# A change to a kernel

A Trainium2 kernel in raw Bass for eight cores. Each change is traced through the code before it is run; then its result is given, and at the end why.

## The inputs

From the reference program:

~~~python
kernel_name = 'mk_perceiver_d1_seqx_r2_5f099f'
~~~

The reference program's inputs, by name, type and shape, before any split over the cores:

~~~text
x: float32 [32, 64, 512]
ctx_512: float32 [32, 512, 256]
L0_xattn_Wq: float32 [512, 512]
L0_xattn_bq: float32 [512]
L0_xattn_Wk: float32 [256, 512]
L0_xattn_bk: float32 [512]
L0_xattn_Wv: float32 [256, 512]
L0_xattn_bv: float32 [512]
L0_attn_Wq: float32 [512, 512]
L0_attn_bq: float32 [512]
L0_attn_gq: float32 [512]
L0_attn_betaq: float32 [512]
L0_attn_Wk: float32 [512, 512]
L0_attn_bk: float32 [512]
L0_attn_gk: float32 [512]
L0_attn_betak: float32 [512]
L0_attn_Wv: float32 [512, 512]
L0_attn_bv: float32 [512]
L0_attn_gv: float32 [512]
L0_attn_betav: float32 [512]
L0_attn_Wfq: float32 [512, 512]
L0_attn_bfq: float32 [512]
L0_attn_Wfk: float32 [512, 512]
L0_attn_bfk: float32 [512]
L0_attn_ga: float32 [512]
L0_attn_ba: float32 [512]
L0_attn_W1: float32 [512, 2048]
L0_attn_b1: float32 [2048]
L0_attn_W2: float32 [2048, 512]
L0_attn_b2: float32 [512]
L0_ffn_gate_w: float32 [512, 8]
L0_ffn_experts: float32 [8, 512, 512]
~~~

## The kernel

This version passes the check below. Parts that the changes do not touch are left out, as marked.

~~~python
import concourse.bass as bass
from concourse import mybir
from contextlib import ExitStack
CORES = 8
B, NQ, D = 32, 64, 512
BC = B // CORES
NK, KD = 512, 256
H, DH = 16, 32
MLP = 2048
E, SLOTS = 8, 8
P = 128
TOK = BC * NQ
T = TOK // P
BPT = P // NQ
DC, CC, KC = D // P, KD // P, NK // P
# ... lines 16 to 22 left out
UNIT = 1024
STAGES, RING = 8, 8
LAG = 3
U_XQ, U_XK, U_XV, U_Q, U_K, U_V, U_FQ, U_FK, U_MLP = 0, 2, 3, 4, 6, 8, 10, 12, 14
# ... lines 27 to 35 left out
U_EXP = U_MLP + 2 * MLP_UNITS
GATHERED = 5
DENSE = E - GATHERED
U_GATHERED = U_EXP + 2 * DENSE
# ... lines 40 to 49 left out
for _name, _width in [("ident", P), ("block_mask", KVW), ("off_batch", TOK), ("head_of_row", H), ("row_to_feature", P),
# ... lines 51 to 57 left out
COLS = ["x_bq", "x_bk", "bfq", "bfk"]
# ... lines 59 to 63 left out
LOADED = list(range(U_FQ)) + [U_FK, U_FK + 1, U_FQ, U_FQ + 1] + list(range(U_MLP, U_GATHERED))
SPLIT = [u for u in LOADED if u not in NATIVE]
RINGED = [u for u in SPLIT if u not in BORROWED]
FINISHED = list(range(U_FQ)) + [U_FQ, U_FQ + 1, U_FK, U_FK + 1] + list(range(U_MLP, U_GATHERED))
# ... lines 68 to 76 left out
def splittable(done):
    if done < U_W1[EARLY]:
        return max(STAGES + done, STAGES + U_FK + 1)
    return max(u for u in range(U_GATHERED) if all(freed_by(v) <= done for v in SPLIT if v <= u))
def split_upto(u):
    return SPLIT[:SPLIT.index(u) + 1]
def stage_slot(n):
    return n % STAGES
def in_stage(u):
    return stage_slot(SPLIT.index(u))
def second_half(j):
    return stage_slot(len(SPLIT) + j)
def build(nc, d, out):
# ... lines 90 to 95 left out
    AX = mybir.AxisListType.X
    PARTS = ((0, 0), (0, 1), (1, 0))
    ctx = ExitStack()
    with ctx:
        def sb(name, shape, dt=fp32):
            return ctx.enter_context(nc.sbuf_tensor(name, shape, dt))
        def sem(name):
            return ctx.enter_context(nc.semaphore(name))
# ... lines 104 to 108 left out
        col = {n: cols[:, i * DC:(i + 1) * DC] for i, n in enumerate(COLS)}
# ... lines 110 to 119 left out
        stage = sb("stage", [P, STAGES, UNIT])
        ring = sb("ring", [P, RING, 2, UNIT], f32r)
        xT = sb("xT", [P, 2, DC, TOK], f32r)
        G_SLOTS = 4
        gT = sb("gT", [P, G_SLOTS, 2, 2, TOK], f32r)
        oT = sb("oT", [P, 2, CC, TOK], f32r)
        qT = sb("qT", [P, 2, DC, TOK], f32r)
        kT = sb("kT", [P, 2, DC, TOK], f32r)
        bk_pair = sb("bk_pair", [P, DC, 2], f32r)
# ... lines 129 to 136 left out
        def place(width):
            at[0] += width
            return area[:, at[0] - width:at[0]]
        qn = place(W).rearrange("p (t f) -> p t f", t=T)
        pqT = qn.rearrange("p t f -> p (t f)").rearrange("p (c q) -> p c q", c=DC)
        kv = place(BC * DC * KVW)
        kn = kv[:, 0:W].rearrange("p (t f) -> p t f", t=T)
        kv = kv.rearrange("p (b c w) -> p b c w", b=BC, c=DC)
        sv = place(T * DC * KVW).rearrange("p (t c w) -> p t c w", t=T, c=DC)
        g32 = place(W).rearrange("p (s f q) -> p s f q", s=2, f=2)
        DENSE_PRODUCTS = DENSE * T
        KEPT = DENSE_PRODUCTS - 4
        kept = area[:, 0:KEPT * D].rearrange("p (n f) -> p n f", n=KEPT)
        held = area[:, KEPT * D:KEPT * D + PARTED * UNIT].rearrange("p (j k f) -> p j k f", j=PARTED, k=2)
        tail_at = KEPT * D + PARTED * UNIT
        wonT = area[:, tail_at:tail_at + 2 * T * P].rearrange("p (g t r) -> p g t r", g=2, t=T)
        routedT = area[:, tail_at + 2 * T * P:tail_at + 2 * T * P + DC * T * ROUTED].rearrange("p (k r) -> p k r", k=DC)
        assert tail_at + 2 * T * P + DC * T * ROUTED <= at[0]
        pk = place(W).rearrange("p (t f) -> p t f", t=T)
        y = pk
        on = place(W).rearrange("p (t f) -> p t f", t=T)
        wcode = on[:, 0, 0:T * P].rearrange("p (t s) -> p t s", t=T)
        wgate = on[:, 1, 0:T * P].rearrange("p (t s) -> p t s", t=T)
        lm = place(TOK)
        picks = lm[:, 0:T * P]
        s0kv = place(BC * DC * HC).rearrange("p (b c h) -> p b c h", b=BC, c=DC)
        gates_t = place(P)
        aT = sb("aT", [P, CC * TOK])
        o32 = aT[:, :].rearrange("p (t c) -> p t c", t=T)
# ... lines 166 to 172 stand in the diff
        probe = sb("probe", [P, DC, BC])
        pm = sb("pm", [P, T, DC, DH])
        phi0 = sb("phi0", [P, DC])
        zero_key = sb("zero_key", [P, DC, HC])
        lneg = sb("lneg", [P, T, 2])
        lsm = sb("lsm", [P, T, 4])
        s0in = sb("s0in", [P, T, BPT * DC])
        den = sb("den", [P, T, DC, HC])
        gates = sb("gates", [P, R])
        top_v = sb("top_v", [P, BPT, SLOTS])
        top_i = sb("top_i", [P, BPT, SLOTS], u32)
        top_f = sb("top_f", [P, BS])
        best = sb("best", [P, 2, T])
        spare = probs[:, :, :].rearrange("p t k -> p (t k)")
        chosen = spare[:, 0:T * ROUTED].rearrange("p (t r) -> p t r", t=T)
        won = spare[:, T * ROUTED:T * ROUTED + 2 * T * P].rearrange("p (g t r) -> p g t r", g=2, t=T)
        raw_T = xn.rearrange("p t (c q) -> p t c q", c=DC)
        spare_T = pT[:, :, :, :].rearrange("p t k q -> p (t k q)")
        routed = (spare_T[:, 0:D], spare_T[:, D:D + WIDTH])
        def native(u):
            return (g32.rearrange("p s f q -> p (s f q)"), spare, spare_T)[U_W1.index(u)]
        def half(u, w):
            if u in BORROWED:
                return (qT, kT)[u - U_EXP][:, w].rearrange("p c q -> p (c q)")
            return ring[:, slot_of(u), w, :]
        gate_of = sb("gate_of", [P, R])
        NORMS = ["x", "x1", "q", "k", "v", "o", "y"]
        bn = {n: sb("bn_" + n, [P, T, 6]) for n in NORMS}
        mv = {n: sb("mv_" + n, [P, T, 2]) for n in NORMS}
        var_eps = {n: sb("var_eps_" + n, [P, T]) for n in NORMS}
        rstd = {n: sb("rstd_" + n, [P, T]) for n in NORMS}
        banks = ctx.enter_context(nc.psum_tensor("banks", [P, 8, 512], fp32))
        col_inv = banks[:, 1, 2 * R:3 * R]
        row_sum = banks[:, 1, 3 * R:3 * R + T]
        XT_BANKS = {"x": (2, 3), "x1": (2, 3), "o": (6, 4), "y": (6, 7)}
        XT_NTH = {"x": 0, "x1": 1, "o": 2, "y": 3}
# ... lines 209 to 215 stand in the diff
        FQ_BANKS = (5, 4)
        KV_PAIRS = ((0, 6), (2, 4))
        ND_PAIRS = (0, 2)
        ON_BANKS = (7, 5)
        H1_BANKS = (0, 1, 7, 5)
        EXPERT_BANKS = (4, 5, 6, 7)
        GATHER_BANKS, ROUTED_BANKS, WON_BANK = (0, 2), (3, 0), 1
        SCATTERS = [(0, 0, PIECES), (1, 0, PIECES // 2), (1, PIECES // 2, PIECES)]
        def piece(n):
            return slice(n * WIDTH, (n + 1) * WIDTH)
        def scattered(t, a, b):
            return banks[:, t * PIECES + a:t * PIECES + b, 0:WIDTH]
        def bank(k):
            return banks[:, k, :]
        def two_banks(k):
            return banks[:, k:k + 2, 0:2 * KVW].rearrange("p a (k w) -> p a k w", k=2)
        def split(ap, n):
            return ap.rearrange("p (a b) -> p a b", a=n)
        def bc(ap, n, shape):
            return ap.unsqueeze(n).broadcast_to(shape)
        def chunks(ap):
            return split(ap, 2)
        def logits_of(t):
            b = bank(LOGIT_BANKS[t])
            return b[:, 0:P], b[:, P:P + 1]
        def scores_of(t):
            b = bank(LOGIT_BANKS[t])
            return b[:, 2 * P:2 * P + H], b[:, 3 * P:3 * P + BPT * DC]
        def q_bank(f):
            return bank(XQ_BANKS[f])[:, 0:TOK]
        def tile_cols(t):
            return slice(t * P, (t + 1) * P)
        in_x = [sem(f"in_x{t}") for t in range(T)]
        in_ident, in_const, in_cols, in_rows, in_bias = (
            sem(n) for n in ("in_ident", "in_const", "in_cols", "in_rows", "in_bias"))
# ... lines 251 to 257 stand in the diff
        mv_ready = {n: sem("mv_ready_" + n) for n in NORMS}
        rstd_ready = {n: sem("rstd_ready_" + n) for n in NORMS}
        norm_ready = {n: sem("norm_ready_" + n) for n in NORMS}
        dve_chain, pool_chain = sem("dve_chain"), sem("pool_chain")
        zeroed, idle_ready = sem("zeroed"), sem("idle_ready")
        bias_high, bias_ready, vec_high, vec_pairs = (sem(n) for n in ("bias_high", "bias_ready", "vec_high", "vec_pairs"))
        gs_mm, raw_mm, raw_ready, mean_ready = (sem(n) for n in ("gs_mm", "raw_mm", "raw_ready", "mean_ready"))
        xn_added, res_ready = [sem(f"xn_added{t}") for t in range(T)], sem("res_ready")
        xT_mm, xT_hi, xT_lo = sem("xT_mm"), sem("xT_hi"), sem("xT_lo")
        qT_hi, qT_lo = sem("qT_hi"), sem("qT_lo")
        aT_ready, s0_mm, s0_ready = sem("aT_ready"), sem("s0_mm"), sem("s0_ready")
        sc_mm, abias_ready, probs_ready, rl_ready = (sem(n) for n in ("sc_mm", "abias_ready", "probs_ready", "rl_ready"))
        pT_mm, pT_ready, pv_mm, o_ready = (sem(n) for n in ("pT_mm", "pT_ready", "pv_mm", "o_ready"))
        oT_mm, oT_hi, oT_lo = sem("oT_mm"), sem("oT_hi"), sem("oT_lo")
        x1_ready, x2_ready = sem("x1_ready"), sem("x2_ready")
        QT_mm, QT_hi, QT_lo = sem("QT_mm"), sem("QT_hi"), sem("QT_lo")
        KT_mm, KT_hi, KT_lo = sem("KT_mm"), sem("KT_hi"), sem("KT_lo")
        ones_set, zero_done = sem("ones_set"), sem("zero_done")
        tanh_0, tanh_q, pq_ready = sem("tanh_0"), sem("tanh_q"), sem("pq_ready")
        tanh_k, pk_ready = sem("tanh_k"), sem("pk_ready")
        pm_ready, lg_mm, lm_ready, exp_ready = sem("pm_ready"), sem("lg_mm"), sem("lm_ready"), sem("exp_ready")
        score_ready, ex_mm, a32_ready = sem("score_ready"), sem("ex_mm"), sem("a32_ready")
        kv_mm, kv_block, kv_ready, nd_mm = sem("kv_mm"), sem("kv_block"), sem("kv_ready"), sem("nd_mm")
        g_raw, g_ready = sem("g_raw"), sem("g_ready")
        gl_mm, gates_ready = sem("gl_mm"), sem("gates_ready")
        cs_mm, sink_done, gates_mm, picks_ready, picks_mm = (
            sem(n) for n in ("cs_mm", "sink_done", "gates_mm", "picks_ready", "picks_mm"))
        kept_ready, added, x3_ready, out_done = (sem(n) for n in ("kept_ready", "added", "x3_ready", "out_done"))
        in_gathered = [sem(f"in_gathered{i}") for i in range(2)]
        won_zeroed, chosen_ready, won_ready, won_mm, wonT_ready = (
            sem(n) for n in ("won_zeroed", "chosen_ready", "won_ready", "won_mm", "wonT_ready"))
        gather_mm, routedT_ready, routed_mm, routed_ready, scatter_mm = (
            sem(n) for n in ("gather_mm", "routedT_ready", "routed_mm", "routed_ready", "scatter_mm"))
        def wait_low(eng, u):
# ... lines 292 to 298 stand in the diff
            else:
                eng.wait_ge(in_unit[in_stage(u)], 16 * (SPLIT.index(u) // STAGES + 1))
        NTH = {"x_v": 1, "q": 2, "k": 3, "v": 4, "fk": 5, "w2": 6, "experts": 7}
        LAST_UNIT = {"x_v": U_XV, "q": U_Q + 1, "k": U_K + 1, "v": U_V + 1, "fk": U_FK + 1, "w2": U_EXP - 1}
        def wait_tile(eng, n, t):
            if t == 0:
                eng.wait_ge(tile0_mm, NTH[n])
            else:
                eng.wait_ge(unit_mm, finished(LAST_UNIT[n]))
        def whole(i, j):
            if i == 0:
                return rows[:, 2 * j:2 * j + 2, :] if j < WHOLE else held[:, j - WHOLE]
            return split(stage[:, second_half(j), :], 2)
        def wait_expert(eng, e, t):
            if t == 0:
                eng.wait_ge(tile0_mm, NTH["experts"] + e)
            else:
                eng.wait_ge(unit_mm, U_EXP + 2 * (e + 1))
        def low(eng, u):
            wait_high(eng, u)
            return eng.tensor_tensor(half(u, 1), stage[:, in_stage(u), :], half(u, 0).bitcast(fp32), ALU.subtract)
        block = ctx.enter_context(nc.Block())
        @block.sync
        def _(sp):
            def unit(u):
                if u in NATIVE:
                    if u == U_W1[0]:
                        sp.wait_ge(pT_mm, T)
                        sp.wait_ge(pv_mm, T)
                    sp.dma_start(native(u), d["weights"][u]).then_inc(in_native, 16)
                else:
# ... lines 330 to 332 left out
                    sp.dma_start(stage[:, in_stage(u), :], d["weights"][u]).then_inc(in_unit[in_stage(u)], 16)
# ... lines 334 to 342 left out
            for t in range(T):
                part = slice(t * HALF // T, (t + 1) * HALF // T)
# ... lines 345 to 357 left out
            for j in range(GATHERED):
                sp.dma_start(whole(0, j), d["weights"][U_GATHERED + j].rearrange("p (k f) -> p k f", k=2))\
                    .then_inc(in_gathered[0], 16)
            for j in range(GATHERED):
                wait_low(sp, SPLIT[len(SPLIT) + j - STAGES])
                sp.dma_start(whole(1, j), d["weights"][U_GATHERED + GATHERED + j].rearrange("p (k f) -> p k f", k=2))\
                    .then_inc(in_gathered[1], 16)
            for n, (t, a, b) in enumerate(SCATTERS):
                part = slice(a * WIDTH, b * WIDTH)
                sp.wait_ge(x3_ready, n + 1)
                sp.dma_start(out[t][:, part], res[:, t, part]).then_inc(out_done, 16)
            sp.wait_ge(out_done, 16 * len(SCATTERS))
        @block.gpsimd
        def _(pool):
            count = [0]
            def edge(ins):
                ins.then_inc(pool_chain, 1)
                count[0] += 1
                return count[0]
            def rsqrt(n, t):
                pool.wait_ge(mv_ready[n], t + 1)
                v = edge(pool.tensor_scalar(var_eps[n][:, t:t + 1], mv[n][:, t, 1:2], LN_EPS, None, ALU.add))
                pool.wait_ge(pool_chain, v)
                pool.tensor_tensor(rstd[n][:, t:t + 1], var_eps[n][:, t:t + 1], minus_half[:, :], ALU.pow)\
                    .then_inc(rstd_ready[n], 1)
            done = [0]
            def lows(upto):
                for u in split_upto(upto)[done[0]:]:
                    if u in POOL_UNITS:
                        low(pool, u).then_inc(lo_pool, 1)
                done[0] = len(split_upto(upto))
            def add_norm(t):
                pool.wait_ge(norm_ready["x1"], t + 1)
                pool.tensor_tensor(res[:, t, :], res[:, t, :], xn[:, t, :], ALU.add).then_inc(xn_added[t], 1)
            v = edge(pool.memset(minus_half[:, :], -0.5))
            pool.memset(pm[:, :, :, :], 0.0).then_inc(zeroed, 1)
# ... lines 394 to 399 stand in the diff
            rsqrt("x1", 1)
            pool.wait_ge(pv_mm, T)
            pool.memset(sv[:, :, :, P:KVW], 1.0).then_inc(ones_set, 1)
            def residual(t):
                pool.wait_ge(norm_ready["o"], t + 1)
                pool.wait_ge(xn_added[t], 1)
                pool.tensor_tensor(res[:, t, :], res[:, t, :], on[:, t, :], ALU.add).then_inc(res_ready, 1)
            rsqrt("q", 0)
            lows(8)
            rsqrt("k", 0)
            lows(9)
            rsqrt("q", 1)
            lows(12)
            rsqrt("k", 1)
            lows(10)
            rsqrt("v", 0)
            lows(11)
            rsqrt("v", 1)
            add_norm(1)
            lows(U_W1[3])
            lows(U_W1[3] + 1)
            rsqrt("o", 0)
            lows(U_W1[3] + 3)
            rsqrt("o", 1)
            residual(0)
            residual(1)
            pool.wait_ge(unit_mm, finished(U_W1[EARLY - 1]))
            pool.memset(won, 0.0).then_inc(won_zeroed, 1)
            lows(U_EXP - 1)
            for t in range(T):
                rsqrt("y", t)
        @block.scalar
# ... lines 432 to 438 stand in the diff
                        act.wait_ge(unit_mm, finished(freed_by(u)))
                    act.copy(half(u, 0), stage[:, in_stage(u), :]).then_inc(hi_split, 1)
                done[0] = max(done[0], len(upto))
            def high_halves(dst, t, bk, mm, nth, ready):
                act.wait_ge(mm, nth)
                for i in range(2):
                    act.copy(dst[:, 0, 2 * i:2 * i + 2, tile_cols(t)], split(bank(bk), DC)[:, 2 * i:2 * i + 2, :])\
# ... lines 446 to 457 stand in the diff
                    f = 2 * u + o
                    act.activation(qT[:, 0, f, :], q_bank(f), ACT.Identity,
                                   bias=col["x_bq"][:, f:f + 1]).then_inc(qT_hi, 1)
            act.activation(phi0[:, :], col["bfk"], ACT.Tanh).then_inc(tanh_0, 1)
            act.wait_ge(unit_mm, U_XK + 1)
            act.copy(aT, banks[:, XK_BANKS, 0:TOK]).then_inc(aT_ready, 1)
            def cross_probs(t):
                act.wait_ge(abias_ready, t + 1)
                act.activation(probs[:, t, :], bank(6 + t), ACT.Exp, bias=abias[:, t:t + 1],
                               accum_out=lsum[:, t:t + 1]).then_inc(probs_ready, 1)
            def probs_copy(t):
                act.wait_ge(pT_mm, t + 1)
                act.copy(pT[:, t], split(bank(2 + t), KC)).then_inc(pT_ready, 1)
            def attended_copy(t):
                act.wait_ge(pv_mm, t + 1)
                act.wait_ge(rl_ready, t + 1)
                act.activation(o32[:, t, :], bank(t)[:, 0:KD], ACT.Copy, scale=rl[:, t:t + 1]).then_inc(o_ready, 1)
            def attended_high(t):
                act.wait_ge(oT_mm, t + 1)
                act.copy(oT[:, 0, :, tile_cols(t)], split(bank(2 + t)[:, 0:CC * P], CC)).then_inc(oT_hi, 1)
            highs(3)
            cross_probs(0)
            act.wait_ge(in_const, 16)
            act.copy(ones_r[:, :], c["ones"])
            probs_copy(0)
            cross_probs(1)
            act.wait_ge(in_bias, 16 * QUADS)
            for i in range(2):
                act.activation(bias[:, i * D:(i + 1) * D], bias_raw[:, i * D:(i + 1) * D], ACT.Copy, scale=c["bias_sign"])\
# ... lines 487 to 490 left out
            highs(6)
# ... lines 492 to 494 left out
            highs(8)
            norm_high("x1", 1)
            highs(9)
            def queries_high(t):
                high_halves(qT, t, QT_BANKS[t], QT_mm, t + 1, QT_hi)
# ... lines 500 to 509 left out
            def query_features(u):
                act.wait_ge(unit_mm, finished(U_FQ + u))
                halves = chunks(bank(FQ_BANKS[u]))
                for o in range(2):
                    f = 2 * u + o
                    ins = act.activation(halves[:, o, :], halves[:, o, :], ACT.Tanh, bias=col["bfq"][:, f:f + 1])
# ... lines 516 to 529 left out
            highs(12)
            keys_high(0)
            highs(13)
            queries_high(1)
            highs(11)
# ... lines 535 to 537 left out
            highs(U_W1[3])
# ... lines 539 to 541 left out
            highs(U_W1[3] + 1)
            query_features(1)
            highs(U_W1[3] + 2)
# ... lines 545 to 548 left out
            highs(U_W1[3] + 4)
            attended_T(1)
            norm_high("o", 1)
            highs(STAGES + U_FK + 1)
            for u in range(MLP_UNITS):
# ... lines 554 to 556 left out
                for o in range(2):
                    f = 2 * u + o
                    ins = act.activation(g32[:, u % 2, o, :], bank(H1_BANKS[u % 4])[:, o * TOK:(o + 1) * TOK], ACT.Gelu,
                                         bias=b1c[:, f:f + 1])
                ins.then_inc(g_raw, 1)
                highs(splittable(U_W1[u] - (u < EARLY)))
# ... lines 563 to 566 left out
            highs(U_GATHERED - 1)
# ... lines 568 to 585 left out
        def _(dve):
            count = [0]
            def edge(ins):
                ins.then_inc(dve_chain, 1)
                count[0] += 1
                return count[0]
            def after(v):
                dve.wait_ge(dve_chain, v)
            done = [0]
            def lows(upto):
                upto = split_upto(min(upto, U_GATHERED - 1))
                for u in upto[done[0]:]:
                    if u not in POOL_UNITS:
                        low(dve, u).then_inc(lo_dve, 1)
                done[0] = max(done[0], len(upto))
            def stats(n, t, ap):
                after(edge(dve.bn_stats(bn[n][:, t, :], ap)))
                dve.bn_aggr(mv[n][:, t, :], bn[n][:, t, :]).then_inc(mv_ready[n], 1)
            def norm(n, t, out_, in_):
                dve.wait_ge(rstd_ready[n], t + 1)
                dve.tensor_scalar(out_, in_, mv[n][:, t, 0:1], rstd[n][:, t:t + 1], ALU.subtract, ALU.mult)\
                    .then_inc(norm_ready[n], 1)
            def like(vector, ap):
                return split(vector, DC) if len(ap.shape) == 3 else vector
            def centre(n, t, out_, in_, gain):
                dve.wait_ge(mv_ready[n], t + 1)
                return edge(dve.scalar_tensor_tensor(out_, in_, mv[n][:, t, 0:1], like(row[gain], in_), ALU.subtract, ALU.mult))
            def scale(n, t, out_, in_, shift, centred):
                after(centred)
                dve.wait_ge(rstd_ready[n], t + 1)
                dve.scalar_tensor_tensor(out_, in_, rstd[n][:, t:t + 1], like(row[shift], in_), ALU.mult, ALU.add)\
                    .then_inc(norm_ready[n], 1)
            def low_halves(dst, t, bk, hi, nth, ready):
                dve.wait_ge(hi, 2 * nth + 2)
                for i in range(2):
                    dve.tensor_tensor(dst[:, 1, 2 * i:2 * i + 2, tile_cols(t)], split(bank(bk), DC)[:, 2 * i:2 * i + 2, :],
                                      dst[:, 0, 2 * i:2 * i + 2, tile_cols(t)].bitcast(fp32), ALU.subtract)\
                        .then_inc(ready, 1)
            def norm_low(n, t):
                low_halves(xT, t, XT_BANKS[n][t], xT_hi, XT_NTH[n] * T + t, xT_lo)
            dve.memset(idle[:, :], 0.0).then_inc(idle_ready, 1)
            for t in range(T):
                dve.wait_ge(in_x[t], 16)
# ... lines 629 to 654 stand in the diff
            dve.wait_ge(in_const, 16)
            dve.wait_ge(tanh_0, 1)
            after(edge(dve.tensor_scalar(phi0[:, :], phi0[:, :], 1.0, None, ALU.add)))
            zk_done = edge(dve.tensor_tensor(zero_key[:, :, :], bc(phi0[:, :], 2, [P, DC, HC]),
                                             bc(c["block_mask"][:, P:KVW], 1, [P, DC, HC]), ALU.mult))
            def attended_low(t):
                dve.wait_ge(oT_hi, t + 1)
                dve.tensor_tensor(oT[:, 1, :, tile_cols(t)], split(bank(2 + t)[:, 0:CC * P], CC),
                                  oT[:, 0, :, tile_cols(t)].bitcast(fp32), ALU.subtract).then_inc(oT_lo, 1)
            for i in range(2):
                dve.wait_ge(bias_high, i + 1)
                part = slice(i * D, (i + 1) * D)
                dve.scalar_tensor_tensor(bias[:, part], bias_raw[:, part], c["bias_low"], bias[:, part].bitcast(fp32),
                                         ALU.mult, ALU.add).then_inc(bias_ready, 1)
                if i == 0:
                    attended_low(0)
            wait_tile(dve, "x_v", 0)
            stats("x1", 0, bank(4))
            norm("x1", 0, xn[:, 0, :], bank(4))
            attended_low(1)
            dve.wait_ge(norm_ready["x1"], 1)
            dve.tensor_tensor(res[:, 0, :], bank(4), xn[:, 0, :], ALU.add).then_inc(xn_added[0], 1)
            norm_low("x1", 0)
            wait_tile(dve, "x_v", 1)
            dve.tensor_tensor(res[:, 1, :], bank(5), res[:, 1, :], ALU.add).then_inc(x1_ready, 1)
            dve.wait_ge(x1_ready, 1)
            stats("x1", 1, res[:, 1, :])
            norm("x1", 1, xn[:, 1, :], res[:, 1, :])
            lows(7)
# ... lines 684 to 696 left out
            def queries_low(t):
                low_halves(qT, t, QT_BANKS[t], QT_hi, t, QT_lo)
            def keys_low(t):
                low_halves(kT, t, KT_BANKS[t], KT_hi, t, KT_lo)
            def probes(t):
                pairs = slice(t * BPT, (t + 1) * BPT)
                dve.wait_ge(QT_mm, t + 1)
                v = edge(dve.tensor_reduce(probe[:, :, pairs], bank(QT_BANKS[t]).rearrange("p (c b q) -> p c b q", c=DC, b=BPT),
                                           AX, ALU.add))
                dve.wait_ge(zeroed, 1)
                after(v)
# ... lines 708 to 711 left out
            def probe_max(t):
                lw, _ = logits_of(t)
                dve.wait_ge(lg_mm, t + 1)
                after(edge(dve.tensor_tensor(lw, lw, c["off_batch"][:, tile_cols(t)], ALU.add)))
                after(edge(dve.tensor_reduce(lneg[:, t, 0:1], lw, AX, ALU.max)))
                dve.tensor_scalar(lneg[:, t, 1:2], lneg[:, t, 0:1], 0.0, -1.0, ALU.max, ALU.mult).then_inc(lm_ready, 1)
            def probe_scores(t):
                lw, s0_exp = logits_of(t)
                dve.wait_ge(exp_ready, t + 1)
                after(edge(dve.tensor_tensor(lsm[:, t, 2:3], lsm[:, t, 0:1], s0_exp, ALU.add)))
                after(edge(dve.reciprocal(lsm[:, t, 3:4], lsm[:, t, 2:3])))
                dve.tensor_scalar(lm[:, tile_cols(t)], lw, lsm[:, t, 3:4], None, ALU.mult)
                mine = slice(t * BPT * DC, (t + 1) * BPT * DC)
                dve.scalar_tensor_tensor(s0in[:, t, :], s0_exp.broadcast_to([P, BPT * DC]), lsm[:, t, 3:4],
                                         c["row_is_bc"][:, mine], ALU.mult, ALU.mult).then_inc(score_ready, 1)
            def weighted_keys(t):
                score, by_batch = scores_of(t)
                dve.wait_ge(ex_mm, t + 1)
                after(zk_done)
                s0_done = edge(dve.tensor_tensor(
# ... lines 732 to 735 left out
                dve.scalar_tensor_tensor(by_head, by_head, 1.0, bc(score, 2, [P, H, DH]), ALU.add, ALU.mult).then_inc(pk_ready, 1)
                return s0_done
            def blocks(t, s0_done):
                dve.wait_ge(kv_mm, t + 1)
                after(s0_done)
                for bt in range(BPT):
# ... lines 742 to 746 left out
                    after(edge(dve.tensor_tensor(sums, sums, s0kv[:, t * BPT + bt].rearrange("p (a k) h -> p a k h", a=2), ALU.add)))
# ... lines 748 to 753 left out
            def inverses(t):
                dve.wait_ge(nd_mm, t + 1)
                after(edge(dve.tensor_scalar(den[:, t, :, :].rearrange("p (a k) h -> p a k h", a=2),
                                             products(t)[:, :, :, P:KVW], DEN_EPS, None, ALU.add)))
                return edge(dve.reciprocal(den[:, t, :, :], den[:, t, :, :]))
            def attended(t):
                after(inverses(t))
                for a in range(2):
                    v = edge(dve.tensor_tensor(
# ... lines 763 to 765 left out
                after(v)
# ... lines 767 to 782 left out
            lows(13)
# ... lines 784 to 805 left out
            lows(STAGES + U_FK + 1)
            for u in range(MLP_UNITS):
# ... lines 808 to 810 left out
                after(edge(dve.tensor_copy(gT[:, u % G_SLOTS, 0], g32[:, u % 2])))
                dve.tensor_tensor(gT[:, u % G_SLOTS, 1], g32[:, u % 2], gT[:, u % G_SLOTS, 0].bitcast(fp32), ALU.subtract)\
                    .then_inc(g_ready, 1)
                lows(splittable(U_W1[u] - (u < EARLY)))
            def x2(t):
                wait_tile(dve, "w2", t)
                dve.wait_ge(res_ready, t + 1)
                dve.tensor_tensor(res[:, t, :], bank(2 + t), res[:, t, :], ALU.add).then_inc(x2_ready, 1)
# ... lines 819 to 826 left out
            def gate_values(t):
                dve.wait_ge(mean_ready, t + 1)
                dve.wait_ge(gl_mm, t + 1)
                return edge(dve.scalar_tensor_tensor(gates[:, t * E:(t + 1) * E], bank(GATE_BANK)[:, t * E:(t + 1) * E],
                                                     rstd["y"][:, t:t + 1], mean_part[:, t, :], ALU.mult, ALU.subtract))
            dve.wait_ge(gs_mm, 1)
            after(edge(dve.tensor_copy(gate_sum[:, :], bank(GATE_BANK)[:, T * E:(T + 1) * E])))
# ... lines 834 to 836 left out
            lows(U_GATHERED - 2)
            gate_values(0)
            lows(U_GATHERED - 1)
# ... lines 840 to 842 left out
            after(gate_values(1))
            dve.tensor_scalar(gates[:, :], gates[:, :], GATE_MIN, None, ALU.max).then_inc(gates_ready, 1)
            y_norm(1)
            for r in range(SINKHORN_ROUNDS):
                dve.wait_ge(cs_mm, r + 1)
                after(edge(dve.reciprocal(col_inv, bank(1)[:, 0:R])))
                after(edge(dve.tensor_tensor(gates[:, :], gates[:, :], col_inv, ALU.mult)))
                after(edge(dve.tensor_reduce(row_sum, split(gates[:, :], T), AX, ALU.add)))
                after(edge(dve.reciprocal(row_sum, row_sum)))
# ... lines 852 to 856 left out
            after(edge(dve.tensor_copy(gates_t[0:R], bank(0)[0:R, 0:P])))
            for b in range(BPT):
                v = edge(dve.max(top_v[0:R, b, :], gates_t[0:R, b * NQ:(b + 1) * NQ]))
            after(v)
            for b in range(BPT):
                v = edge(dve.max_index(top_i[0:R, b, :], top_v[0:R, b, :], gates_t[0:R, b * NQ:(b + 1) * NQ]))
            after(v)
            for b in range(BPT):
                v = edge(dve.tensor_scalar(top_f[0:R, b * SLOTS:(b + 1) * SLOTS], top_i[0:R, b, :], float(b * NQ), None, ALU.add))
            after(v)
# ... lines 867 to 871 left out
            after(edge(dve.scalar_tensor_tensor(wcode, slots, c["token_id"], bc(c["slot_code"], 1, [P, T, P]),
                                                ALU.is_equal, ALU.mult)))
            after(edge(dve.tensor_reduce(best[:, 0, :], wcode, AX, ALU.max)))
            after(edge(dve.tensor_scalar(best[:, 1, :], best[:, 0, :], 0.5, None, ALU.max)))
            after(edge(dve.tensor_tensor(wcode, wcode, bc(best[:, 1, :], 2, [P, T, P]), ALU.is_equal)))
# ... lines 877 to 887 left out
            after(edge(dve.tensor_tensor(by_expert[0], by_expert[1], bc(gates[:, :], 2, [P, R, BS]), ALU.mult)))
            after(edge(dve.tensor_reduce(gate_of[:, :], by_expert[0], AX, ALU.add)))
            last = {}
            for i, n in enumerate(ADD_ORDER):
# ... lines 892 to 900 left out
                dve.scalar_tensor_tensor(res[:, t, :], product, gate_of[:, t * E + e:t * E + e + 1], res[:, t, :],
                                         ALU.mult, ALU.add).then_inc(added, 1)
                last[t] = i + 1
            for n, (t, a, b) in enumerate(SCATTERS):
# ... lines 905 to 907 left out
                dve.tensor_tensor(part, part, scattered(t, a, b), ALU.add).then_inc(x3_ready, 1)
        @block.tensor
        def _(pe):
# ... lines 911 to 918 left out
            BY_OUTPUT = [(o, part, k) for o in range(2) for part in PARTS for k in range(DC)]
            BY_PART = [(o, part, k) for part in PARTS for o in range(2) for k in range(DC)]
            BY_INPUT = [(o, part, 2 * i + k) for i in range(2) for o in range(2) for part in PARTS for k in range(2)]
            def chunks_of(bk):
                return [bank(bk)[:, o * TOK:(o + 1) * TOK] for o in range(2)]
            def stationary(u, outs, x, ready=lambda l, k: None, order=BY_OUTPUT):
                wait_high(pe, u)
                met, done = set(), [0, 0]
                for o, (w, l), k in order:
                    if w == 1 and "low" not in met:
                        wait_low(pe, u)
                        met.add("low")
                    if (l, k) not in met:
                        ready(l, k)
                        met.add((l, k))
                    at = k * 256 + o * P
                    ins = pe.matmul(outs[o], half(u, w)[:, at:at + P], x[:, l, k, :],
                                    start=(done[o] == 0), stop=(done[o] == len(PARTS) * DC - 1))
                    done[o] += 1
                ins.then_inc(unit_mm, 1)
# ... lines 939 to 943 left out
            def moving(u, out_, x, first=False, last=True, between=lambda k: None, ready=lambda l: None):
                wait_high(pe, u)
                for n, (w, l) in enumerate(PARTS):
# ... lines 947 to 950 left out
                    for k in range(2):
                        ins = pe.matmul(out_, x(l, k), half(u, w)[:, k * D:(k + 1) * D],
# ... lines 953 to 955 left out
            def projection(u, t, bks, xT_, bias_=None, ready=lambda l, i: None, between=lambda: None, within=lambda k: None):
                if bias_ is not None:
                    add_bias(bank(bks[t]), bias_)
                for i in range(2):
                    ins = moving(u + i, bank(bks[t]), lambda l, k: xT_[:, l, 2 * i + k, tile_cols(t)], last=(i == 1),
                                 ready=lambda l: ready(l, i), between=lambda k: within(6 * i + k))
                    if t == T - 1:
                        ins.then_inc(unit_mm, 1)
                    if i == 0:
                        between()
                if t == 0:
                    ins.then_inc(tile0_mm, 1)
            def norm_transposes(n, t, bk, src, mm):
                pe.wait_ge(norm_ready[n], t + 1)
                transposes(bk, lambda k: src[:, t, k * P:(k + 1) * P], DC).then_inc(mm, 1)
            def x_transposes(n, t, src):
                norm_transposes(n, t, XT_BANKS[n][t], src, xT_mm)
            def half_ready(n, t, i, l=1):
                pe.wait_ge(xT_lo if l == 1 else xT_hi, 2 * (XT_NTH[n] * T + t) + i + 1)
            def both_ready(n):
                def ready(l, k):
                    if k % 2 == 0:
                        half_ready(n, T - 1, k // 2, l)
                return ready
            pe.wait_ge(idle_ready, 1)
            def load_up(n, bk=7):
                for _ in range(n):
                    pe.matmul(bank(bk), res[:, 0, 0:P], res[:, 0, :], start=True, stop=True)
            keep_clock(8)
            pe.wait_ge(in_x[0], 16)
            load_up(2)
            pe.wait_ge(in_ident, 16)
            for t in range(T):
                x_transposes("x", t, xn)
            load_up(1)
# ... lines 991 to 1008 stand in the diff
                for k in range(CC):
                    for bt in range(BPT):
                        b = t * BPT + bt
# ... lines 1012 to 1017 stand in the diff
            def probs_context(t, chunks=range(KC)):
                pe.wait_ge(in_ctx[t], 16)
                pe.wait_ge(pT_ready, t + 1)
                for k in chunks:
                    for bt in range(BPT):
                        ins = pe.matmul(bank(t)[bt * NQ:(bt + 1) * NQ, 0:KD], pT[:, t, k, bt * NQ:(bt + 1) * NQ],
                                        ctxs[:, t * BPT + bt, k, :], start=(k == 0), stop=(k == KC - 1))
                if k == KC - 1:
                    ins.then_inc(pv_mm, 1)
            def attended_transposes(t):
                pe.wait_ge(o_ready, t + 1)
                transposes(2 + t, lambda k: o32[:, t, k * P:(k + 1) * P], CC).then_inc(oT_mm, 1)
            def attended_values(t):
                moving(U_XV, bank(4 + t), lambda l, k: oT[:, l, k, tile_cols(t)],
                       ready=lambda l: pe.wait_ge((oT_hi, oT_lo)[l], t + 1))\
                    .then_inc(unit_mm if t == T - 1 else tile0_mm, 1)
            probs_transposes(0)
            pe.matmul(bank(4), ident, res[:, 0, :], start=True, stop=False)
            probs_context(0)
            probs_transposes(1)
            add_bias(bank(4), "x_bv", first=False)
            attended_transposes(0)
            add_bias(bank(5), "x_bv")
            probs_context(1, range(KC // 2))
            attended_values(0)
            probs_context(1, range(KC // 2, KC))
            add_bias(bank(Q_BANKS[0]), "bq")
            attended_transposes(1)
# ... lines 1046 to 1055 left out
            def probe_logits(t):
# ... lines 1057 to 1059 left out
                for l in range(2):
                    for k in range(DC):
                        ins = pe.matmul(lw[k * DH:(k + 1) * DH, :], pm[:, t, k, :], kT[:, l, k, tile_cols(t)].bitcast(fp32),
                                        start=(l == 0), stop=(l == 1))
                ins.then_inc(lg_mm, 1)
            def token_scores(t):
                pe.wait_ge(score_ready, t + 1)
                score, by_batch = scores_of(t)
                pe.matmul(score, lm[:, tile_cols(t)], c["head_of_row"], start=True, stop=True)
# ... lines 1069 to 1074 left out
            def query_features(u):
                if u == 1:
                    pe.wait_ge(KT_lo, 2 * T)
                stationary(U_FQ + u, chunks_of(FQ_BANKS[u]), qT, lambda l, k: pe.wait_ge((QT_hi, QT_lo)[l], 2 + k // 2 + 1))
# ... lines 1079 to 1100 left out
            def early_up(u, t):
                wait_unit(pe, U_W1[u])
                pe.wait_ge(a32_ready, t + 1)
                for o in range(2):
                    for k in range(DC):
                        at = k * 256 + o * P
                        ins = pe.matmul(bank(H1_BANKS[u])[:, o * TOK + t * P:o * TOK + (t + 1) * P],
# ... lines 1108 to 1144 left out
            def down(u, t, between=lambda k: None):
                last = u == MLP_UNITS - 1
                ins = moving(U_W2[u], bank(2 + t), lambda l, k: gT[:, u % G_SLOTS, l, k, tile_cols(t)], last=last, between=between)
# ... lines 1148 to 1151 left out
            for what, u in MLP_ORDER[EARLY:-SKEW]:
                if what == "w1":
                    if u >= 4:
                        pe.wait_ge(g_raw, u - 3)
                    stationary(U_W1[u], chunks_of(H1_BANKS[u % 4]), xT,
# ... lines 1157 to 1205 left out
            def dense(n, i):
# ... lines 1207 to 1209 left out
                ins = moving(U_EXP + 2 * e + i, bank(EXPERT_BANKS[n % len(EXPERT_BANKS)]),
                             lambda l, k: xT[:, l, 2 * i + k, tile_cols(t)],
# ... lines 1212 to 1256 left out
            def from_parted(t):
                for n in range(PIECES):
                    mine = slice(n * P // PIECES, (n + 1) * P // PIECES)
# ... lines 1260 to 1268 left out
def constants():
# ... lines 1270 to 1280 left out
    put("off_batch", np.where(b[:, None] == np.arange(TOK)[None, :] // NQ, 0.0, -1e30))
# ... lines 1282 to 1292 left out
def kernel(**inputs):
# ... lines 1294 to 1298 left out
    def stationary(w):
        return [w[:, j:j + 256].reshape(4, P, 256).transpose(1, 0, 2).reshape(P, UNIT) for j in range(0, w.shape[1], 256)]
# ... lines 1301 to 1303 left out
    w1, w2 = stationary(at["W1"]), moving(at["W2"])
    units = stationary(a["L0_xattn_Wq"]) + stationary(a["L0_xattn_Wk"].T) + moving(a["L0_xattn_Wv"])
    units += moving(at["Wq"]) + moving(at["Wk"]) + moving(at["Wv"]) + stationary(at["Wfq"]) + moving(at["Wfk"])
    units += [(w1 if what == "w1" else w2)[u] for what, u in MLP_ORDER]
    experts = [moving(a["L0_ffn_experts"][e]) for e in range(E)]
    units += [half for e in range(DENSE) for half in experts[e]]
# ... lines 1310 to 1324 left out
    for core in range(CORES):
# ... lines 1326 to 1338 left out
~~~

## The check

Each version is built for the chip and then run in the instruction-level simulator with its race detector on. The run must end, and the outputs must be finite and agree with the reference within bounds. A version can fail by a data race, a semaphore race, a deadlock, NaN or inf, wrong values, a read of memory that it has not written, or a refusal by the build. The simulator fills memory that was never written with NaN and refuses most reads of bytes that still belong to an earlier tile. The race detector takes semaphore waits and drains, with what follows from them, as order. Queue order serves between TensorE's matmuls and transposes, except in the row-tile case below; on another engine it does not order a compute instruction's write after an earlier compute instruction's read, whatever the distance. It also counts as data races, when nothing orders them, two engines on one PSUM bank and 32-partition quadrant, reads included; two matmuls from different row tiles of one tiling mode into one bank and quadrant; and two Pool instructions in which different Q7 cores both read or both write the same 16 partitions, the cores being counted from each operand's start partition. A wait on an engine's compute instruction covers its earlier compute instructions. Most reads of SBUF or PSUM bytes last written under another tensor's name are refused, padding included.

## Change 1, to the kernel above

~~~diff
--- before.py
+++ after.py
@@ -166,7 +166,7 @@
         aT = aT[:, :].rearrange("p (c q) -> p c q", c=CC)
         minus_half = sb("minus_half", [P, 1])
         s0 = sb("s0", [P, T])
-        amax = sb("amax", [P, T, 2])
+        amax = sb("amax", [P, T, 1])
         abias = sb("abias", [P, T])
         lsum = sb("lsum", [P, T])
         rl = sb("rl", [P, T])
@@ -209,7 +209,7 @@
         GATE_BANK = 0
         RAW_BANK = 1
         S0_BANKS = (3, 5)
-        XQ_BANKS, XK_BANKS = (0, 1, 6, 7), slice(0, 2)
+        XQ_BANKS, XK_BANKS = (0, 1, 6, 7), slice(4, 6)
         Q_BANKS, K_BANKS, V_BANKS = (0, 4), (1, 5), (6, 2)
         QT_BANKS, KT_BANKS = (7, 3), (0, 4)
         LOGIT_BANKS, FK_BANKS = QT_BANKS, K_BANKS
@@ -251,7 +251,7 @@
         in_ctx, in_ctxT = [sem(f"in_ctx{t}") for t in range(T)], sem("in_ctxT")
         in_unit = [sem(f"in_unit{s}") for s in range(STAGES)]
         in_native = sem("in_native")
-        hi_split = sem("hi_split")
+        first_high, hi_split = sem("first_high"), sem("hi_split")
         lo_dve, lo_pool = sem("lo_dve"), sem("lo_pool")
         unit_mm = sem("unit_mm")
         tile0_mm = sem("tile0_mm")
@@ -292,7 +292,10 @@
             on_pool = u in POOL_UNITS
             eng.wait_ge(lo_pool if on_pool else lo_dve, len([v for v in split_upto(u) if (v in POOL_UNITS) == on_pool]))
         def wait_high(eng, u):
-            eng.wait_ge(hi_split, len(split_upto(u)))
+            if u == U_XQ:
+                eng.wait_ge(first_high, 1)
+            else:
+                eng.wait_ge(hi_split, len(split_upto(u)) - 1)
         def wait_unit(eng, u):
             if u in NATIVE:
                 eng.wait_ge(in_native, 16 * (U_W1.index(u) + 1))
@@ -394,6 +397,9 @@
             pool.wait_ge(pool_chain, v)
             for t in range(T):
                 rsqrt("x", t)
+            lows(0)
+            pool.wait_ge(vec_high, 1)
+            pool.tensor_tensor(bk_pair[:, :, 1], col["x_bk"], bk_pair[:, :, 0].bitcast(fp32), ALU.subtract).then_inc(vec_pairs, 1)
             lows(4)
             rsqrt("x1", 0)
             lows(6)
@@ -432,7 +438,7 @@
         def _(act):
             done = [0]
             def highs(upto):
-                upto = split_upto(min(upto, U_GATHERED - 1))
+                upto = split_upto(min(upto, U_GATHERED - 1))[1:]
                 for u in upto[done[0]:]:
                     wait_unit(act, u)
                     if freed_by(u) >= 0:
@@ -446,12 +452,12 @@
                         .then_inc(ready, 1)
             def norm_high(n, t):
                 high_halves(xT, t, XT_BANKS[n][t], xT_mm, XT_NTH[n] * T + t + 1, xT_hi)
-            highs(0)
             norm_high("x", 0)
             norm_high("x", 1)
-            highs(2)
+            highs(1)
             act.wait_ge(in_cols, 16)
             act.copy(bk_pair[:, :, 0], col["x_bk"]).then_inc(vec_high, 1)
+            highs(2)
             for u in range(2):
                 act.wait_ge(unit_mm, U_XQ + u + 1)
                 for o in range(2):
@@ -629,26 +635,29 @@
                 stats("x", t, res[:, t, :])
             for t in range(T):
                 norm("x", t, xn[:, t, :], res[:, t, :])
+            wait_unit(dve, U_XQ)
+            dve.tensor_copy(half(U_XQ, 0), stage[:, in_stage(U_XQ), :]).then_inc(first_high, 1)
             norm_low("x", 0)
             norm_low("x", 1)
             lows(2)
-            dve.wait_ge(vec_high, 1)
-            dve.tensor_tensor(bk_pair[:, :, 1], col["x_bk"], bk_pair[:, :, 0].bitcast(fp32), ALU.subtract).then_inc(vec_pairs, 1)
             for f in range(DC):
                 dve.wait_ge(qT_hi, f + 1)
                 dve.scalar_tensor_tensor(qT[:, 1, f, :], q_bank(f),
                                          col["x_bq"][:, f:f + 1], qT[:, 0, f, :].bitcast(fp32),
                                          ALU.add, ALU.subtract).then_inc(qT_lo, 1)
-            dve.wait_ge(s0_mm, 1)
             for t in range(T):
-                dve.tensor_reduce(s0[:, t:t + 1], bank(S0_BANKS[t])[:, 0:2], AX, ALU.add).then_inc(s0_ready, 1)
-            dve.wait_ge(s0_ready, T)
-            for t in range(T):
+                if t == 0:
+                    dve.wait_ge(s0_mm, 1)
+                    dve.tensor_reduce(s0[:, 0:1], bank(S0_BANKS[0])[:, 0:2], AX, ALU.add).then_inc(s0_ready, 1)
                 dve.wait_ge(sc_mm, t + 1)
-                after(edge(dve.tensor_reduce(amax[:, t, 0:1], bank(6 + t), AX, ALU.max)))
-                after(edge(dve.tensor_tensor(amax[:, t, 1:2], amax[:, t, 0:1], s0[:, t:t + 1], ALU.add)))
-                dve.tensor_tensor(abias[:, t:t + 1], s0[:, t:t + 1], amax[:, t, 1:2], ALU.subtract)\
-                    .then_inc(abias_ready, 1)
+                max_done = edge(dve.tensor_reduce(amax[:, t, 0:1], bank(6 + t), AX, ALU.max))
+                if t == 1:
+                    dve.wait_ge(s0_mm, 2)
+                    dve.tensor_reduce(s0[:, 1:2], bank(S0_BANKS[1])[:, 0:2], AX, ALU.add).then_inc(s0_ready, 1)
+                after(max_done)
+                dve.wait_ge(s0_ready, t + 1)
+                dve.scalar_tensor_tensor(abias[:, t:t + 1], amax[:, t, 0:1], s0[:, t:t + 1], s0[:, t:t + 1],
+                                         ALU.add, ALU.subtract, reverse1=True).then_inc(abias_ready, 1)
             for t in range(T):
                 dve.wait_ge(probs_ready, t + 1)
                 dve.reciprocal(rl[:, t:t + 1], lsum[:, t:t + 1]).then_inc(rl_ready, 1)
@@ -991,18 +1000,15 @@
             for u in range(2):
                 stationary(U_XQ + u, [q_bank(2 * u + o) for o in range(2)], xT, both_ready("x") if u == 0 else lambda l, k: None,
                            BY_PART if u == 0 else BY_OUTPUT)
-            def by_key_bias(chunks):
-                for t in range(T):
-                    for k in chunks:
-                        for l in range(2):
-                            ins = pe.matmul(bank(S0_BANKS[t])[:, 0:2], qT[:, l, k, tile_cols(t)], bk_pair[:, k, :],
-                                            start=(k == 0 and l == 0), stop=(k == DC - 1 and l == 1))
-                return ins
+            def by_key_bias(t):
+                for k in range(DC):
+                    for l in range(2):
+                        ins = pe.matmul(bank(S0_BANKS[t])[:, 0:2], qT[:, l, k, tile_cols(t)], bk_pair[:, k, :],
+                                        start=(k == 0 and l == 0), stop=(k == DC - 1 and l == 1))
+                ins.then_inc(s0_mm, 1)
+            stationary(U_XK, [banks[:, XK_BANKS][:, o, 0:TOK] for o in range(2)], qT, lambda l, k: pe.wait_ge((qT_hi, qT_lo)[l], k + 1), BY_INPUT)
             pe.wait_ge(vec_pairs, 1)
-            pe.wait_ge(qT_lo, 2)
-            by_key_bias(range(2))
-            stationary(U_XK, [banks[:, XK_BANKS][:, o, 0:TOK] for o in range(2)], qT, lambda l, k: pe.wait_ge((qT_hi, qT_lo)[l], k + 1), BY_INPUT)
-            by_key_bias(range(2, DC)).then_inc(s0_mm, 1)
+            by_key_bias(0)
             pe.wait_ge(in_ctxT, 16)
             pe.wait_ge(aT_ready, 1)
             for t in range(T):
@@ -1012,6 +1018,7 @@
                         ins = pe.matmul(bank(6 + t)[bt * NQ:(bt + 1) * NQ, :], aT[:, k, b * NQ:(b + 1) * NQ], ctxT[:, k, b, :],
                                         start=(k == 0), stop=(k == CC - 1))
                 ins.then_inc(sc_mm, 1)
+            by_key_bias(1)
             def probs_transposes(t):
                 pe.wait_ge(probs_ready, t + 1)
                 transposes(2 + t, lambda k: probs[:, t, k * P:(k + 1) * P], KC).then_inc(pT_mm, 1)
~~~

### Trace

1. The hunks, in order:
- `amax` shrinks from `[P, T, 2]` to `[P, T, 1]`.
- `XK_BANKS` moves from banks 0-1 to banks 4-5.
- Semaphore `first_high` is added.
- `wait_high` sends `U_XQ` to `first_high` and subtracts one from every `hi_split` count.
- Pool gains `lows(0)`, a wait on `vec_high`, and the `bk_pair[:, :, 1]` subtraction that raises `vec_pairs`.
- ACT `highs` drops the first unit by `[1:]`.
- ACT drops `highs(0)`, places `highs(1)` before the `bk_pair` copy and `highs(2)` after it.
- DVE gains the unit 0 high copy, loses the `bk_pair` low half, and gets reordered `s0`, `amax` and `abias` work with one `scalar_tensor_tensor(... reverse1=True)`.
- PE `by_key_bias` becomes one call per `t`: bank 3 before the scores, bank 5 after them.

2. Counts of the split. `SPLIT` starts 0, 1, 2, since the native units are W1 units. ACT slices `[1:]`: `highs(1)` handles [1] with `done=1`, `highs(2)` handles [2] with `done=2`, `highs(3)` handles [3]. `wait_high(1)` needs `hi_split` 2-1=1, `wait_high(2)` needs 2, and the last split unit of n needs n-1. ACT emits exactly n-1 increments in that order. Unit 0 needs `first_high` 1, raised once by DVE. The counts agree.

3. Is the DVE copy ordered with everything on its bytes? `wait_unit(dve, U_XQ)` waits for `in_unit[0]` at 16. The copy writes `half(0, 0)`, a ring slot of type f32r, from fp32 stage data, the form `gT` uses in `dve.tensor_copy(gT[...], g32[...])`. Both PE and `low` call `wait_high` on `first_high`. A later load of stage slot 0 follows the low of unit 0 if the left-out guard is of the `wait_low` kind; that low itself waited on the copy, so the copy's read is covered on Pool or DVE alike. The ACT write that reuses the ring slot waits on `unit_mm`, which PE raises after having waited for `first_high` and the low half. Ordered.

4. Can the new waits form a cycle? DVE reaches the copy after `norm("x", 1)`, which needs Pool `rsqrt("x", 1)`, issued before Pool `lows(0)`. If unit 0 is a Pool unit, `lows(0)` waits for the DVE copy, which needs nothing later from Pool. Pool then waits for `vec_high`, from ACT after both `norm_high("x")` calls, `highs(1)` and `in_cols`. Those need PE transposes and the load of unit 1, no product. Should unit 1 be a Pool unit, its low comes in `lows(4)`, after `vec_high`, which still does not depend on `unit_mm`. PE asks `vec_pairs` only after XK. `highs(2)` comes before ACT's first `unit_mm` wait, and XK needs `hi_split` 2. No cycle.

5. The Pool subtraction. Its operands are SBUF only, inputs `[P, DC]` and output `[P, DC]` of f32r, as in the Pool lows. It has no `in_cols` wait of its own, but `vec_high` follows ACT's `in_cols` wait and the write of `bk_pair[:, :, 0]`, so both inputs are covered. PE takes `vec_pairs` 1 before reading either column. The old DVE wait on `vec_high` guarded only the moved line; `col["x_bq"]` is read by DVE behind `qT_hi`, raised after ACT's `in_cols` wait.

6. Banks 4 and 5 under XK. Could an engine still be reading them? Earlier printed uses are banks 2 and 3 for x transposes, 7 for `load_up`, and 0, 1, 6, 7 for XQ; `keep_clock` is a PE routine left out. ACT copies `banks[:, 4:6, 0:TOK]` to `aT` after `unit_mm` 3. In that time PE runs `by_key_bias(0)` into bank 3, another bank. PE waits for `aT_ready` 1 before the scores, hence before `by_key_bias(1)` into bank 5 and the later `bank(4)` seed. The Trainium skill's PSUM page makes different banks free of collision, so the overlap is clean.

7. Bank 3 itself. Its earlier readers are ACT and DVE for `xT` of t=1. `both_ready("x")` makes PE wait for `xT_hi` and `xT_lo` up to 2*1+2=4, all four of each. XQ came before, so these reads have ended. XK also waits for `qT_hi` and `qT_lo` through 4, so `by_key_bias(0)` reads complete `qT` although `pe.wait_ge(qT_lo, 2)` went, and banks 6 and 7 are free for the scores.

8. The accumulation groups. `by_key_bias(t)` has 8 matmuls, start at k=0,l=0 and stop at k=3,l=1, in one bank. The old interleaving between `S0_BANKS` is gone. No open group shares bank 5: XK stopped and its result was copied. Numerically each sum keeps the same terms.

9. DVE for t=0: `s0_mm` 1, reduce bank 3, `s0_ready` 1; `sc_mm` 1, reduce bank 6. PE may be writing bank 7 then, or bank 5 next, neither touched by DVE. For t=1: `sc_mm` 2, reduce bank 7, `s0_mm` 2, reduce bank 5, `s0_ready` 2. `after(max_done)` covers `amax` and `s0_ready` covers `s0`. The increments come in queue order on one engine, so each wait has one meaning. PE emits both `s0_mm` without needing `abias`.

10. The fused formula. Old: `s0 - (amax + s0)`. New: op0 gives `amax + s0`; op1 reversed gives `s0 - (amax + s0)`. Same value and sign, same rounding in fp32. All operands are `[P, 1]` in SBUF from partition 0, so the quadrant warning on the VectorE page does not apply. The `reverse1` keyword of this builder cannot be checked from printed lines. No printed reader uses the dropped `amax` column.

11. Reuse after the scores. `probs_transposes(1)` writes bank 3 after `probs_ready` 2, which follows `abias_ready` 2 and so both `s0` reduces. `add_bias(bank(5), "x_bv")` follows it in PE order, so bank 5 has been read. `bank(0)` for `probs_context(0)` had its q reads closed by `qT_lo`. All closed.

12. Weighing: no fault certain or possible was found in printed lines. The riskiest access is `by_key_bias(1)` into bank 5, which ACT reads for `aT`; `pe.wait_ge(aT_ready, 1)` closes it. What remains open is the `reverse1` keyword and the left-out stage guard. The forecast is a pass.

Verdict before the run: it passes the check (chance of passing: 87 in 100).

### Result

The version passed the check. It also gave the right result on a Trainium2 chip.

## Why change 1 passed

A near version failed with a data race:

~~~text
PsumBankConflict: PSUM bank conflict (core 0): PE WRITE(banks) and the earlier DVE READ(banks) both use PSUM bank 0, partitions 0-31, and nothing orders them: the earlier instruction is DVE instruction #14 and engine PE is only synchronized with DVE instructions through #13.
[cut]
~~~

From that version to this one:

~~~diff
--- before.py
+++ after.py
@@ -210,5 +210,5 @@
         RAW_BANK = 1
         S0_BANKS = (3, 5)
-        XQ_BANKS, XK_BANKS = (0, 1, 6, 7), slice(0, 2)
+        XQ_BANKS, XK_BANKS = (0, 1, 6, 7), slice(4, 6)
         Q_BANKS, K_BANKS, V_BANKS = (0, 4), (1, 5), (6, 2)
         QT_BANKS, KT_BANKS = (7, 3), (0, 4)
~~~

Change 1 removes `pe.wait_ge(qT_lo, 2)`. In the old kernel that line made PE wait until DVE had read `q_bank(0)` and `q_bank(1)`, in banks 0 and 1, before XK wrote them.

Without it, XK orders its own inputs only. `BY_INPUT` starts with part (0, 0), so the first matmul into `outs[0]` waits for `qT_hi` 1, an ACT count. `qT_lo` 1 is asked only at part (0, 1). With `slice(0, 2)` that first matmul would write bank 0 while DVE may still be reading `q_bank(0)` for the low half of f=0.

The near version's message names PE WRITE and DVE READ on bank 0. `XK_BANKS`, the only line that differs, places XK's PE writes, and the only printed DVE read of bank 0 before XK is that `scalar_tensor_tensor` for f=0, so the pair is XK's write and this read. Bank 1 would have been safe, since o=1 comes after `qT_lo` 2.

`XK_BANKS = ... slice(4, 6)` removes the overlap: the printed lines give banks 4 and 5 no earlier reader. Their later PE writes follow `pe.wait_ge(aT_ready, 1)`, which covers ACT's copy.

The deciding rule is in the PSUM page and the check: two engines on one bank and quadrant need order, and different banks do not.

The trace in hindsight. Step 6 decided it: it lists XQ on banks 0, 1, 6, 7 and finds banks 4 and 5 free. The real risk was only half closed, however. Step 7 treats the removed `pe.wait_ge(qT_lo, 2)` as a guard on `qT` data and does not say that it also kept XK off banks 0 and 1. Step 12 then names `by_key_bias(1)` into bank 5 as riskiest, while the near run shows XK's output banks to be the critical choice. The result settles the open doubt over `reverse1=True`, which builds and gives right values, and the left-out stage guard that step 3 rested on, as far as the check and the chip run show.

To carry over. When a semaphore wait before a matmul is removed, check which PSUM reads it closed as well as which operand it made ready, and compare the first output bank written with the banks that another engine is still reading.
